# A change to a kernel

A Trainium2 kernel in raw Bass. Each change is traced through the code before it is run; then its result is given, and at the end why.

## The inputs

The reference program's inputs, by name, type and shape:

~~~text
x: float32 [3125, 64]
src: int32 [100000]
dst: int32 [100000]
edge_weight: float32 [100000]
L1_gnn_W_self: float32 [64, 64]
L1_gnn_b_self: float32 [64]
L1_gnn_W_neigh: float32 [64, 64]
L1_gnn_b_neigh: float32 [64]
L2_gnn_Wxz: float32 [3, 64, 64]
L2_gnn_bxz: float32 [64]
L2_gnn_Whz: float32 [3, 64, 64]
L2_gnn_bhz: float32 [64]
L2_gnn_Wxr: float32 [3, 64, 64]
L2_gnn_bxr: float32 [64]
L2_gnn_Whr: float32 [3, 64, 64]
L2_gnn_bhr: float32 [64]
L2_gnn_Wxh: float32 [3, 64, 64]
L2_gnn_bxh: float32 [64]
L2_gnn_Whh: float32 [3, 64, 64]
L2_gnn_bhh: float32 [64]
L3_gnn_qTrans: float32 [64, 64]
L3_gnn_kTrans: float32 [64, 64]
L3_gnn_vTrans: float32 [64, 64]
~~~

## The kernel

This version passes the check below. Parts that the changes do not touch are left out, as marked.

~~~python
import math
from contextlib import ExitStack
import concourse.bass as bass
from concourse import mybir
P = 128
N = 3125
D = 64
E = 100000
HEADS = 4
HD = D // HEADS
T = -(-N // P)
NR = T * P
LAST = N - (T - 1) * P
G = 10
GE = G * P
NG = -(-E // GE)
ECP = NG * G
EDGE_TILES = -(-E // P)
WHOLE_TILES = E // P
REST = E - WHOLE_TILES * P
CHUNK_TILES = -(-ECP // P)
TAIL = 2
OWN_AT = [sum(G - i for i in range(j)) * P for j in range(G + 1)]
CELLS = NR * NR
TILE_CELLS = NR * P
ZEROED_AHEAD = 2
LOAD_EVERY = 2
LOADS_FROM = T - ZEROED_AHEAD
assert NG % 2 and LOADS_FROM + LOAD_EVERY * (T - 1) <= NG
PAD = NR - 1
BANK = 512
CHUNKS = [(c, min(BANK, NR - c)) for c in range(0, NR, BANK)]
PAIRS = T // 2
NPROP = 6
PIECE = 5
# ... lines 36 to 63 left out
def place_rows(eng, k, parts_dram, side, n, placed):
    cols = slice(CHUNKS[n][0], sum(CHUNKS[n]))
    for i, part in enumerate((QPART, KPART)[side]):
        eng.dma_start(rows_of(k)[side][i * HD:(i + 1) * HD, :, cols],
                      parts_dram[part, side, :, :, cols].rearrange("h d n -> d h n")).then_inc(placed[n], 16)
def gnn_layers(nc, x, src, dst, edge_weight, W_self, b_self, W_neigh, b_neigh,
               Wxz, bxz, bhz, Wxh, bxh, bhh, qTrans, kTrans, vTrans, out):
    with ExitStack() as ctx:
        def sb(name, shape, dt, c=ctx):
            return c.enter_context(nc.sbuf_tensor(name, shape, dt))
        table = nc.dram_tensor("table", [CELLS + GE, 2], F32, kind="Internal").ap()
        weights_dram = nc.dram_tensor("weights_dram", [NR * NR], F32, kind="Internal").ap()
        counts_dram = nc.dram_tensor("counts_dram", [NR * NR], F32, kind="Internal").ap()
# ... lines 77 to 93 left out
        parts_dram = nc.dram_tensor("parts_dram", [3, 2, HEADS, HD, NR], BF16, kind="Internal").ap()
        rows_stored, q_placed, k_placed = [[ctx.enter_context(nc.semaphore(f"{name}{n}")) for n in range(len(CHUNKS))]
                                           for name in ("rows_stored", "q_placed", "k_placed")]
        with ExitStack() as c:
            tables_and_products(nc, c, k, sb, table, weights_dram, counts_dram, x, src, dst, edge_weight,
# ... lines 99 to 102 left out
def tiles_of(n):
    c0, w = CHUNKS[n]
    return slice(c0 // P, (c0 + w) // P)
# ... lines 106 to 125 left out
def tables_and_products(nc, c, k, sb, table, weights_dram, counts_dram, x_in, src, dst, edge_weight,
                        W_self, b_self, W_neigh, b_neigh, Wxz, bxz, bhz, Wxh, bxh, bhh, qTrans, kTrans, vTrans,
                        parts_dram, rows_stored, q_placed, k_placed):
    def sem(name):
        return c.enter_context(nc.semaphore(name))
# ... lines 131 to 136 left out
    ZEROS = 2 * NR // 4
# ... lines 138 to 141 left out
    keys, dst_row, dst_tile, w_e = [take([P, ECP], F32) for _ in range(4)]
    parts = take([P, ECP, 6], BF16)
# ... lines 144 to 150 left out
    cells = k["held"][:, 0:2 * NR].rearrange("p (s c two) -> p s c two", c=P, two=2)
    w_whole = k["held"][:, 2 * NR:3 * NR].rearrange("p (q f) -> p q f", q=PIECES)
    w_runs = w_whole[:, :, 0:PIECE * P]
    w_rows = w_runs.rearrange("p q (s c) -> p q s c", c=P)
    zeros = acc[:].rearrange("p t f -> p (t f)")
    take = carver(k["held"][:, 3 * NR:4 * NR])
# ... lines 157 to 165 left out
    tiles_iota, partition = take([P, T], F32), take([P, 1], F32)
# ... lines 167 to 176 left out
    term = sb("term", [P, 4, 2 * D], F32, c)
    halves_sum = sb("halves_sum", [P, D], F32, c)
    gates = (acc, h)
    centred = term[:, :, D:2 * D]
    rest = term[:].rearrange("p t f -> p (t f)")
    squares = c_both[:, 0].rearrange("p q f -> p (q f)")[:, 0:T * D].rearrange("p (t f) -> p t f", f=D)
    piece = [4, PIECE, P]
    ring = ring_area[:].rearrange("p (q j s c) -> p q j s c", q=PIECES, s=PIECE, c=P)
    held = k["held"][:].rearrange("p (q j s c) -> p q j s c", q=PIECES, s=PIECE, c=P)
    kept = kept_area[:].rearrange("p (q j s c) -> p q j s c", q=4, s=PIECE, c=P)
    second = c_both[:, 1].rearrange("p q f -> p (q f)")
    spare = second[:, 0:math.prod(piece)]
    resident = [[held[:, q] for q in range(PIECES)],
                [kept[:, q] for q in range(4)] + [spare.rearrange("p (j s c) -> p j s c", s=PIECE, c=P)]]
    h_t = second[0:D + 1, math.prod(piece):math.prod(piece) + BANK]
    last = c_rows[:, 0]
    row_parts = xs[:, 0].rearrange("p t f -> p (t f)")[:, 0:3 * BANK].bitcast(BF16).rearrange(
        "p (b n c) -> p b n c", b=2, n=3)
    clipped, scale = sb("deg_clipped", [P, 2, T], F32, c), sb("scale", [P, 7, T], F32, c)
    DINV, DIS, NDIS, INV, ROOT, TWICE, CHEB = range(7)
    banks = c.enter_context(nc.psum_tensor("banks", [P, 8, BANK], F32))
    key_row = [banks[:, 3 * b:3 * b + 3].rearrange("p a c -> p (a c)")[:, 0:GE] for b in range(2)]
    numbers = banks[:, 5, GE - 2 * BANK:]
    totals, turned = banks[:, 6:8], banks[:, 3:5]
    in_degrees = slice(8 * G, 8 * G + T)
    own_mask, all_mask = masks[:, 0:GE], masks[:, P:P + GE]
    row_numbers, tile_numbers = numbers[:, 0:P], numbers[:, P:P + T]
    NEAR, WIDE, TURN, SIDES = banks[:, 2], banks[:, 4], banks[0:D, 6], (banks[:, 7], banks[:, 3])
    PROJECTED, VALUES = (banks[:, 2], banks[:, 5]), (banks[:, 7], banks[:, 3])
    NC = len(CHUNKS)
    SMOOTH, SAGE, CHEB1, CHEB2 = (0, 1, 2), 3, 4, 5
    pads_set, edges_landed = sem("pads_set"), sem("edges_landed")
    weights_landed = sem("weights_landed")
    zeros_ready, dummies_zeroed, tiles_zeroed = sem("zeros_ready"), sem("dummies_zeroed"), sem("tiles_zeroed")
    quarter_zeroed = sem("quarter_zeroed")
    small_cleared, small_landed = sem("small_cleared"), sem("small_landed")
    dve_step, pool_step, turned_copied = sem("dve_step"), sem("pool_step"), sem("turned_copied")
    keys_ready = sem("keys_ready")
    raw_ready, edges_turned, edges_read = sem("raw_ready"), sem("edges_turned"), sem("edges_read")
# ... lines 216 to 222 stand in the diff
    later_added, last_found = sem("later_added"), sem("last_found")
    cells_ready, carry_step, carry_ready = sem("cells_ready"), sem("carry_step"), sem("carry_ready")
    body_landed, tail_landed = sem("body_landed"), sem("tail_landed")
    groups_landed, slots_free = sem("groups_landed"), sem("slots_free")
    scratch_read, counts_kept = sem("scratch_read"), sem("counts_kept")
    kept_out_stored, tail_stored, deg_summed = sem("kept_out_stored"), sem("tail_stored"), sem("deg_summed")
    turned_ready = sem("turned_ready")
    half_landed = [sem(f"half_landed{f}") for f in range(2)]
    cells_landed, w_split, c_split = sem("cells_landed"), sem("w_split"), sem("c_split")
    var_ready_a, std_ready_a = sem("var_ready_a"), sem("std_ready_a")
    w_stored, c_stored = sem("w_stored"), [sem(f"c_stored{b}") for b in range(2)]
    FILLED = CHUNK_TILES - 1
    LAST_ROWS = WHOLE_TILES - FILLED * P
    halves = (slice(0, 2 * PIECE), slice(2 * PIECE, T))
    assert {n for n in FIRST_STREAMED} | {KEPT[1], NC - 1} == set(range(NC)) and 4 * (NC - 1) == T - 1
    sums_ready, sums_read = sem("sums_ready"), sem("sums_read")
    post_filled, post_read = sem("post_filled"), sem("post_read")
    side_turned, side_copied = sem("side_turned"), sem("side_copied")
    side_filled, side_read = sem("side_filled"), sem("side_read")
    xs_ready, consts_set, post_step = sem("xs_ready"), sem("consts_set"), sem("post_step")
    var_ready, std_ready = sem("var_ready"), sem("std_ready")
    deg_ready, root_ready = sem("deg_clipped_ready"), sem("deg_root_ready")
    gate_ready, gate_done = sem("gate_ready"), sem("gate_done")
    piece_landed = [sem(f"piece_landed{q}") for q in range(PIECES)]
    piece_used = [sem(f"piece_used{q}") for q in range(PIECES)]
    kept_landed = [[sem(f"kept_landed{r}_{q}") for q in range(PIECES)] for r in range(len(KEPT))]
    last_landed = sem("last_landed")
    h_ready, h_turned, h_copied = sem("h_ready_c"), sem("h_turned_c"), sem("h_copied_c")
    projected, values_made, values_copied = sem("projected"), sem("values_made"), sem("values_copied")
    parts_step, parts_ready = sem("parts_step"), sem("parts_ready")
    def streams(prop):
        return (FIRST_STREAMED, SECOND_STREAMED)[prop] if prop < 2 else STREAMED
    def order_of(prop):
        return SECOND_ORDER if prop == 1 else tuple(range(NC))
    def all_blocks():
        return [(prop, n) for prop in range(NPROP) for n in order_of(prop)]
    def begun(prop, n):
        return 4 * n if prop == 1 and n <= NC - 2 else 0
    def source_order(prop, n):
# ... lines 262 to 273 left out
            return True, late[-1]
        return False, [s for s in source_order(prop, n) if s // PIECE == q][-1]
    def reads_ring(prop, n):
        return n in streams(prop) or (prop, n) == (1, NC - 2)
    loaded, released, counts = {}, {}, [[0, 0] for q in range(PIECES)]
    latest = [None] * PIECES
    for g, (prop, n) in enumerate(all_blocks()):
        if not reads_ring(prop, n):
            continue
        for q in pieces_of(prop, n):
            if n in streams(prop):
                loaded[prop, n, q] = (counts[q][0], latest[q])
                counts[q][0] += 1
            if last_of_piece(prop, n, q) == (False, source_order(prop, n)[-1]):
                latest[q] = (sums_ready, g + 1)
            else:
                counts[q][1] += 1
                released[prop, n, q] = True
                latest[q] = (piece_used[q], counts[q][1])
    def loads_of(n):
        return (1, SAGE) if n == KEPT[0] else (0, SAGE)
    def side_number(prop, n):
        return (prop - SAGE) * NC + n
    def turned_beside(prop, n):
        following = (prop, n + 1) if n + 1 < NC else (prop + 1, 0)
        return following if prop > 1 and following[0] in (SAGE, CHEB1) else None
    def sums_bank(g):
        prop, n = all_blocks()[g]
        return 2 + n if prop == 1 and 1 <= n <= NC - 2 else g % 2
    with nc.Block() as block:
        @block.sync
        def _(sp):
            for tile, dram, landed in ((src_i, src, edges_landed), (dst_i, dst, edges_landed),
                                       (w_raw, edge_weight, weights_landed)):
                sp.dma_start(tile[:, 0:FILLED], dram[0:FILLED * P * P].rearrange("(c t e) -> t c e", t=P, e=P)
                             ).then_inc(landed, 16)
            sp.wait_ge(pads_set, 3)
            for tile, dram, landed in ((src_i, src, edges_landed), (dst_i, dst, edges_landed),
                                       (w_raw, edge_weight, weights_landed)):
                sp.dma_start(tile[0:LAST_ROWS, FILLED],
# ... lines 314 to 319 stand in the diff
                     (self_in[:], W_self), (neigh_in[:, 0], W_neigh), (neigh_in[:, 1], W_neigh),
                     (k["qk"][:, 0:D], qTrans), (k["qk"][:, D:2 * D], kTrans), (k["v"][:], vTrans)]
            for g, w in enumerate((Wxz, Wxh)):
                cols = slice(g * D, (g + 1) * D)
                small += [(k["cheb0"][0:D, cols], w[0]), (cheb2_in[:, cols], w[2])]
                for half in range(2):
                    rows = slice(half * D, (half + 1) * D)
                    small += [(k["cheb1"][rows, cols], w[1]), (k["cheb2"][rows, cols], w[2])]
            for to, frm in small:
                sp.dma_start(to, frm).then_inc(small_landed, 16)
            row = slice(D, D + 1)
            for to, frm in ((k["w_self"][row, :], b_self), (bias_in[row, 0:D], b_neigh),
# ... lines 332 to 337 stand in the diff
            sp.wait_ge(scratch_read, 1)
            for prop in range(NPROP):
                dram = counts_dram if prop < SAGE else weights_dram
                for n in order_of(prop):
                    if prop == 0 and n < NC - 2:
                        tiles_stored(tiles_of(n).stop - 1)
                    if prop == 0 and n == NC - 2:
                        tiles_stored(KEPT_OUT - 1)
                    if n in streams(prop):
                        if prop == 1 and n == 0:
                            sp.wait_ge(kept_out_stored, 16)
                        tiles = 3 if prop == 0 and n == NC - 2 else 4
                        for q in pieces_of(prop, n):
                            free = loaded[prop, n, q][1]
                            if free:
                                sp.wait_ge(free[0], free[1])
                            part = slice(max(begun(prop, n) - q * PIECE, 0), PIECE)
                            sp.dma_start(ring[:, q, 0:tiles, part], piece_of(dram, n, q, tiles)[:, :, part]
                                         ).then_inc(piece_landed[q], 16)
                    elif n in KEPT and prop in loads_of(n):
                        r = KEPT.index(n)
                        if prop == 1:
                            sp.wait_ge(w_split, T + 1)
                            sp.wait_ge(counts_kept, 3)
                            sp.wait_ge(deg_summed, 2)
                            sp.wait_ge(w_stored, 16 * (T + 1))
                            sp.wait_ge(tail_stored, 16)
                        elif prop:
                            sp.wait_ge(sums_ready, NC * (prop - 1) + n + 1)
                        else:
                            sp.wait_ge(xs_ready, NC)
                        for q in range(PIECES):
                            if prop == 0 and q == PIECES - 1:
                                sp.wait_ge(c_stored[1], 16 * PAIRS)
                            sp.dma_start(resident[r][q], piece_of(dram, n, q)).then_inc(kept_landed[r][q], 16)
                    elif n == NC - 1 and prop == SAGE:
                        sp.wait_ge(sums_ready, NC * (prop - 1) + n + 1)
                        sp.dma_start(c_both[:, 0, :, 0:PIECE * P],
                                     by_tile(dram)[T - 1].rearrange("p (q f) -> p q f", q=PIECES)).then_inc(last_landed, 16)
        @block.scalar
        def _(act):
            act.wait_ge(zeros_ready, 1)
            act.wait_ge(edges_landed, 16 * 6)
            blocks = table[0:CELLS].rearrange("(t p c) two -> t p (c two)", p=P, c=NR)
            act.dma_start(table[CELLS:CELLS + GE].rearrange("(p j) two -> p (j two)", p=P),
                          zeros[:, 0:2 * G]).then_inc(dummies_zeroed, 16)
            def zero_tile(t):
                for quarter in range(4):
# ... lines 386 to 395 stand in the diff
                act.wait_ge(group_started, start)
                zero_tile(t)
            act.wait_ge(var_ready_a, 1)
            nc.scalar.activation(stat[:, 2], stat[:, 1], ACT.Sqrt).then_inc(std_ready_a, 1)
            whole = table[0:CELLS].rearrange("(d p f) two -> d p (f two)", d=T, p=P)
            for done in (w_stored, *c_stored):
                act.sem_inc(done, 16)
            def load(t):
                need = act.value_load(load_need[0:1, bass.ds(t, 1)], min_val=1, max_val=NG)
                act.wait_ge(groups_landed, need)
                act.dma_start(cells[:].rearrange("p s c two -> p (s c two)"),
                              whole[bass.ds(t, 1)].rearrange("a p f -> (a p) f")).then_inc(cells_landed, 16)
            def split(t, b, n):
                act.wait_ge(cells_landed, 16 * t + 16)
                act.wait_ge(w_stored, 16 * t + 16)
                act.wait_ge(c_stored[b], 16 * n + 16)
                for s in range(T):
                    ins = nc.scalar.activation(w_rows[:, s // PIECE, s % PIECE], cells[:, s, :, 0], ACT.Copy,
                                               accum_out=deg_parts[:, s, bass.ds(t, 1)])
                ins.then_inc(w_split, 1)
                nc.scalar.copy(c_both[:, b, :, 0:PIECE * P], cells[:, :, :, 1].rearrange("p (q s) c -> p q (s c)", q=PIECES)
                               ).then_inc(c_split, 1)
            def store(t, b, at_need=True):
                if at_need:
                    start = act.value_load(store_need[0:1, bass.ds(t, 1)], min_val=1, max_val=NG)
                    act.wait_ge(groups_landed, start)
                for matrix, tile, done in ((counts_dram, c_both[:, b, :, 0:PIECE * P], c_stored[b]),
                                           (weights_dram, w_runs, w_stored)):
                    act.dma_start(by_tile(matrix)[bass.ds(t, 1)].rearrange("a p (q f) -> (a p) q f", q=PIECES), tile
                                  ).then_inc(done, 16)
            def split_done(t):
                act.wait_ge(w_split, t + 1)
                act.wait_ge(c_split, t + 1)
            load(0)
            split(0, 0, 0)
            def pass_on(q, j):
                t = 4 * q + j
                split_done(t)
                load(t + 1)
# ... lines 435 to 442 left out
            nc.scalar.copy(k["w_neigh"][:], turned[:, 0, 0:D]).then_inc(turned_copied, 1)
            nc.scalar.copy(k["w_self"][0:D, :], turned[0:D, 0, D:2 * D]).then_inc(turned_copied, 1)
# ... lines 445 to 454 left out
            nc.scalar.copy(w_runs, cells[:, :, :, 0].rearrange("p (q s) c -> p q (s c)", q=PIECES)).then_inc(w_split, 1)
# ... lines 456 to 458 left out
            for f, half in enumerate(halves):
                act.dma_start(cells[:, half].rearrange("p s c two -> p (s c two)"),
# ... lines 461 to 467 left out
            for f, half in enumerate(halves):
                act.wait_ge(half_landed[f], 16)
                qs = slice(half.start // PIECE, half.stop // PIECE)
                nc.scalar.copy(w_runs[:, qs], cells[:, half, :, 0].rearrange("p (q s) c -> p q (s c)", s=PIECE)
# ... lines 472 to 487 left out
            def copy_h(n):
# ... lines 489 to 492 left out
                nc.scalar.copy(h_t[0:D, 0:w], TURN[:, 0:w]).then_inc(h_copied, 1)
            def copy_values(n):
                ts = tiles_of(n)
                act.wait_ge(values_made, n + 1)
                nc.scalar.copy(acc[:, ts], VALUES[n % 2][:, 0:CHUNKS[n][1] // P * D].rearrange("p (t f) -> p t f", f=D)
                               ).then_inc(values_copied, 1)
            def copy_turned(prop, n):
# ... lines 500 to 503 left out
                nc.scalar.copy(h_t[0:D, 0:w], TURN[:, 0:w]).then_inc(side_copied, 1)
            for prop in range(1, NPROP):
                for place, n in enumerate(order_of(prop)):
# ... lines 507 to 521 left out
                    nc.scalar.copy(y_t[:, g % 2, 0:w], banks[:, sums_bank(g), 0:w]).then_inc(sums_read, 1)
# ... lines 523 to 532 left out
        def _(dve):
# ... lines 534 to 538 left out
            nc.vector.memset(src_i[:, FILLED], PAD).then_inc(pads_set, 1)
            nc.vector.memset(dst_i[:, FILLED], PAD).then_inc(pads_set, 1)
            nc.vector.memset(w_raw[:, FILLED], 0.0).then_inc(pads_set, 1)
            nc.vector.memset(zeros, 0.0).then_inc(zeros_ready, 1)
            link(nc.vector.memset(ones_f[:], 1.0))
            nc.vector.memset(k["deg_in"][:], 0.0)
            nc.vector.memset(k["x"][:, T - 1, :], 0.0).then_inc(small_cleared, 1)
            nc.vector.memset(ones_bf[:], 1.0).then_inc(small_cleared, 1)
            nc.vector.memset(zero_bf[:], 0.0).then_inc(small_cleared, 1)
            nc.vector.memset(masks[:, P:P + GE], 1.0).then_inc(masks_set, 1)
            nc.vector.memset(parts[:], 0.0).then_inc(parts_cleared, 1)
            dve.wait_ge(edges_landed, 16 * 6)
            link(nc.vector.tensor_scalar(high_i[:], dst_i[:], P.bit_length() - 1, None, ALU.logical_shift_right))
            nc.vector.tensor_scalar(low_i[:], src_i[:], P - 1, None, ALU.bitwise_and)
            link(nc.vector.tensor_tensor(keys_raw[:], src_i[:], dst_i[:], ALU.add))
            link(nc.vector.scalar_tensor_tensor(keys_raw[:], high_i[:], float(TILE_CELLS - P), keys_raw[:],
                                                ALU.mult, ALU.add))
            nc.vector.scalar_tensor_tensor(keys_raw[:], low_i[:], float(NR - 1), keys_raw[:],
                                           ALU.mult, ALU.add).then_inc(keys_ready, 1)
            nc.vector.tensor_copy(high_raw[:], high_i[:]).then_inc(raw_ready, 1)
            link(nc.vector.tensor_scalar(dst_i[:], dst_i[:], P - 1, None, ALU.bitwise_and))
            nc.vector.tensor_copy(low_raw[:], dst_i[:]).then_inc(raw_ready, 1)
            def edges_of(to, banks, n):
                dve.wait_ge(edges_turned, n)
                nc.vector.tensor_copy(to[:], banks[:].rearrange("p a r -> p (a r)")[:, 0:ECP]).then_inc(edges_read, 1)
                dve.wait_ge(edges_read, n)
            edges_of(dst_tile, totals, 1)
            of_groups = dst_tile[:].rearrange("p (g j) -> p g j", j=G)
            nc.vector.tensor_reduce(extremes[:, 0], of_groups, AX.X, ALU.max)
            nc.vector.tensor_reduce(extremes[:, 1], of_groups, AX.X, ALU.min).then_inc(extremes_ready, 1)
            edges_of(keys, turned, 2)
            nc.vector.tensor_copy(keys_now[:].rearrange("p b j -> p (b j)"), keys[:, 0:2 * G]).then_inc(first_keys, 1)
            edges_of(dst_row, totals, 3)
            dve.wait_ge(pool_step, 8)
            nc.vector.tensor_copy(masks[:, 0:P], not_before[:]).then_inc(masks_set, 1)
            nc.vector.tensor_copy(row_numbers, rows_iota[:]).then_inc(masks_set, 1)
            dve.wait_ge(extremes_turned, 1)
            nc.vector.tensor_reduce(group_extremes[:, 0:1], turned[0:NG, 1, 0:P], AX.X, ALU.max)
            link(nc.vector.tensor_reduce(group_extremes[:, 1:2], turned[0:NG, 1, P:2 * P], AX.X, ALU.min))
            nc.vector.tensor_scalar(uses[:, 1], tiles_iota[0:NG, :], group_extremes[:, 0:1], group_less[0:NG, :],
# ... lines 579 to 585 stand in the diff
            nc.vector.tensor_reduce(tile_uses[:, 1:2], turned[0:T, 1, 2 * P:2 * P + NG], AX.X, ALU.min
                                    ).then_inc(extremes_ready, 1)
            nc.vector.tensor_scalar(schedule[:, 0], tiles_iota[0:1, :], float(LOAD_EVERY), float(LOADS_FROM),
                                    ALU.mult, ALU.add)
            nc.vector.tensor_scalar(schedule[:, 1], tiles_iota[0:1, :], float(1 - ZEROED_AHEAD), None, ALU.add)
            link(nc.vector.memset(load_at[:, T:T + 1], float(NG)))
            dve.wait_ge(extremes_turned, 3)
            link(nc.vector.tensor_tensor(load_at[:, 0:T], turned[0:1, 1, 0:T], schedule[:, 0], ALU.max))
            nc.vector.tensor_copy(load_need[:], load_at[:, 0:T]).then_inc(needs_ready, 1)
            nc.vector.tensor_scalar(store_need[:], load_at[:, 1:T + 1], 1.0, float(NG), ALU.add, ALU.min
                                    ).then_inc(needs_ready, 1)
            nc.vector.scalar_tensor_tensor(zero_need[:], turned[0:1, 1, P:P + T], float(NG + 1), schedule[:, 1],
                                           ALU.add, ALU.min).then_inc(needs_ready, 1)
            nc.vector.tensor_copy(tile_numbers, tiles_iota[:]).then_inc(masks_set, 1)
            dve.wait_ge(masks_set, 4)
            def compare_tail(g, b):
                for i in range(TAIL):
                    ins = nc.vector.scalar_tensor_tensor(
                        equal_tail[:, b, i, :], key_row[b], keys[:, bass.ds(g * G - TAIL + i, 1)], all_mask,
                        ALU.is_equal, ALU.mult, accum_out=later_tail[:, b, i:i + 1])
                ins.then_inc(tail_compared, 1)
            def compare_own(g, b, more=True, first=False):
                for j in range(G):
                    ins = nc.vector.scalar_tensor_tensor(
                        equal[b][:, OWN_AT[j]:OWN_AT[j + 1]], key_row[b][:, j * P:GE], keys[:, bass.ds(g * G + j, 1)],
                        own_mask[:, 0:GE - j * P], ALU.is_equal, ALU.mult, accum_out=later[:, b, j:j + 1])
                if more:
                    ins = nc.vector.tensor_copy(keys_now[:, b], keys[:, bass.ds((g + 2) * G, G)])
                ins.then_inc(compared, 1)
# ... lines 615 to 621 stand in the diff
                                        dst_row[:, edges].unsqueeze(2).to_broadcast([P, G, P]), ALU.is_equal)
                nc.vector.tensor_tensor(is_tile[:, b], tile_numbers.unsqueeze(1).to_broadcast([P, G, T]),
                                        dst_tile[:, edges].unsqueeze(2).to_broadcast([P, G, T]), ALU.is_equal
                                        ).then_inc(equal_ready, 1)
            def choose_cells(g, b, slot, final=False):
                dve.wait_ge(slots_free, g + 1)
                at = bass.ds(slot, 1)
                sums_of = amount[:, at].rearrange("p a j two -> p (a j) two")
                dve.wait_ge(totals_ready, g + 1)
                sums = totals[:, b, 0:8 * G].rearrange("p (j c) -> p j c", c=8)[:, :, 0:6]
                nc.vector.tensor_tensor(k["deg_in"][:], k["deg_in"][:], totals[:, b, in_degrees], ALU.add
                                        ).then_inc(degrees_added, 1)
                nc.vector.tensor_reduce(sums_of, sums.rearrange("p j (two n) -> p j two n", n=3), AX.X, ALU.add
                                        ).then_inc(totals_free, 1)
                tail = slice(G - TAIL, G)
                if not final:
                    dve.wait_ge(totals_free, g + 3)
                    nc.vector.scalar_tensor_tensor(
                        carried[:], later[:, b, tail].unsqueeze(2).to_broadcast([P, TAIL, 2]), 1.0,
                        sums_of[:, tail], ALU.is_equal, ALU.mult).then_inc(carry_step, 1)
                    dve.wait_ge(tail_compared, g + 1)
                    dve.wait_ge(carry_step, 5 * g + 1)
                    nc.vector.tensor_tensor(later[:, b, tail], later[:, b, tail], later_tail[:, 1 - b], ALU.add
                                            ).then_inc(later_added, 1)
                    dve.wait_ge(later_added, g + 1)
                nc.vector.scalar_tensor_tensor(last_rel[:], later[:, b], 1.0, keys_rel[:, b], ALU.is_equal, ALU.mult
                                               ).then_inc(last_found, 1)
                dve.wait_ge(last_found, g + 1)
                nc.vector.tensor_tensor(cell[:, at].rearrange("p a j -> p (a j)"), last_rel[:], dummy[:], ALU.add).then_inc(cells_ready, 1)
                if not final:
                    for n in range(3):
                        part = carried_parts[:, :, :, n]
                        ins = nc.vector.tensor_copy(part, carried[:])
                        if n < 2:
                            ins.then_inc(carry_step, 1)
                            dve.wait_ge(carry_step, 5 * g + 2 * n + 2)
                            nc.vector.tensor_tensor(carried[:], carried[:], part, ALU.subtract).then_inc(carry_step, 1)
                            dve.wait_ge(carry_step, 5 * g + 2 * n + 3)
                    ins.then_inc(carry_ready, 1)
            dve.sem_inc(totals_free, 2)
            dve.sem_inc(slots_free, SLOTS)
# ... lines 663 to 694 left out
            row = slice(D, D + 1)
            link(nc.vector.tensor_tensor(k["cheb0"][0:D, :], k["cheb0"][0:D, :], cheb2_in[:], ALU.subtract))
# ... lines 697 to 711 left out
            dve.sem_inc(scratch_read, 1)
# ... lines 713 to 757 left out
            def keep_counts(n):
# ... lines 759 to 765 left out
                for f, half in enumerate(halves):
                    dve.wait_ge(half_landed[f], 16)
                    qs = slice(half.start // PIECE, half.stop // PIECE)
# ... lines 769 to 785 left out
            def split_rows(n):
# ... lines 787 to 791 left out
                for i in range(3):
                    part = row_parts[:, n % 2, i, 0:w]
                    if i == 2:
                        nc.vector.tensor_copy(part, left).then_inc(parts_ready, 1)
                        break
                    nc.vector.tensor_copy(part, left).then_inc(parts_step, 1)
                    dve.wait_ge(parts_step, 4 * n + 2 * i + 1)
                    nc.vector.tensor_tensor(rest[:, 0:w], left, part, ALU.subtract).then_inc(parts_step, 1)
# ... lines 800 to 802 left out
            for prop in range(NPROP):
                for place, n in enumerate(order_of(prop)):
# ... lines 805 to 811 left out
                    if g == 0:
                        dve.wait_ge(tiles_zeroed, T)
# ... lines 814 to 847 left out
                    elif prop == CHEB1:
# ... lines 849 to 855 left out
                        for f, part in enumerate(gates):
                            cols = slice(f * D, f * D + D)
                            ins = nc.vector.tensor_tensor(part[:, ts], side[:, :, cols], term[:, 0:tiles, cols], ALU.add)
                        ins.then_inc(side_read, 1)
                        dve.wait_ge(side_read, m + 1)
                    else:
# ... lines 862 to 864 left out
                        for f, part in enumerate(gates):
                            ins = nc.vector.tensor_tensor(part[:, ts], part[:, ts], term[:, 0:tiles, f * D:f * D + D],
# ... lines 867 to 872 left out
                        dve.sem_inc(h_ready, 1)
# ... lines 874 to 877 left out
        def _(pe):
            pe.wait_ge(pool_step, 2)
            def turn_edges(tile, banks):
                for n in range(CHUNK_TILES):
                    ins = nc.tensor.transpose(banks[:, n // 4, n % 4 * P:(n % 4 + 1) * P], tile[:, n], k["ident"][:])
                ins.then_inc(edges_turned, 1)
            pe.wait_ge(raw_ready, 1)
            turn_edges(high_raw, totals)
# ... lines 886 to 888 left out
            pe.wait_ge(edges_read, 1)
            turn_edges(low_raw, totals)
            pe.wait_ge(edges_read, 2)
# ... lines 892 to 895 left out
            pe.wait_ge(edges_read, 3)
            turn_edges(w_raw, totals)
# ... lines 898 to 910 left out
            pe.wait_ge(edges_read, 4)
            def add_up(g, b, carry=True):
                pe.wait_ge(totals_free, g + 1)
                nc.tensor.matmul(totals[:, b, 0:in_degrees.stop], zero_bf[:], zero_bf[:, 0:in_degrees.stop], start=True, stop=False,
                                 skip_group_check=True)
                pe.wait_ge(equal_ready, g + 1)
                for m in range(G):
                    sums = totals[:, b, 8 * m:8 * m + 6]
# ... lines 919 to 922 left out
                for j in range(G):
                    ins = nc.tensor.matmul(totals[:, b, in_degrees], is_row[:, b, j, :], is_tile[:, b, j, :], start=False,
                                           stop=True, skip_group_check=True)
                if carry:
                    pe.wait_ge(carry_ready, g)
                    for m in range(G):
                        for i in range(TAIL):
                            ins = nc.tensor.matmul(totals[:, b, 8 * m:8 * m + 6], equal_tail[:, b, i, m * P:(m + 1) * P],
                                                   carried_parts[:, i].rearrange("p two n -> p (two n)"), start=False,
# ... lines 932 to 1064 left out
                            if g == 1:
                                pe.wait_ge(consts_set, 1)
                                pe.wait_ge(turned_copied, 2)
                            if g == NC * 2:
                                pe.wait_ge(consts_set, 2)
                            if g:
                                by_nodes(g - 1)
                            if prop in (SAGE, CHEB1):
                                beside(prop, n)
                            if turned_beside(prop, n):
                                turn_h(*turned_beside(prop, n))
                            if prop == CHEB2 and n >= 2:
                                turn_next(n - 2)
                        if prop == CHEB2 and n >= 2 and i == later:
                            project(n - 2)
                    for s in beside_first(n):
                        if prop == 0 and put_off(n, s):
                            ins = second_beside(n, s, rows_for(s))
                            if (prop, n, s // PIECE) in released and last_of_piece(prop, n, s // PIECE) == (True, s):
                                ins.then_inc(piece_used[s // PIECE], 1)
            by_nodes(NC * NPROP - 1)
            for n in (NC - 2, NC - 1):
                turn_next(n)
                project(n)
        @block.gpsimd
        def _(pool):
            pool.wait_ge(dve_step, 1)
            nc.gpsimd.affine_select(out=k["ident"][:], in_=ones_f[:], compare_op=ALU.is_equal, fill=0.0, base=0,
                                    pattern=[[-1, P]], channel_multiplier=1).then_inc(pool_step, 1)
            nc.gpsimd.affine_select(out=not_before[:], in_=ones_f[:], compare_op=ALU.is_ge, fill=0.0, base=0,
                                    pattern=[[1, P]], channel_multiplier=-1).then_inc(pool_step, 1)
            nc.gpsimd.iota(rows_iota[:], pattern=[[1, P]], base=0, channel_multiplier=0,
                           allow_small_or_imprecise_dtypes=True).then_inc(pool_step, 1)
            nc.gpsimd.iota(tiles_iota[:], pattern=[[1, T]], base=0, channel_multiplier=0,
                           allow_small_or_imprecise_dtypes=True).then_inc(pool_step, 1)
            nc.gpsimd.iota(landed_count[:], pattern=[[1, 1]], base=1, channel_multiplier=1,
                           allow_small_or_imprecise_dtypes=True).then_inc(pool_step, 1)
            nc.gpsimd.iota(group_less[:], pattern=[[1, 1]], base=-NG, channel_multiplier=1,
                           allow_small_or_imprecise_dtypes=True).then_inc(pool_step, 1)
            nc.gpsimd.iota(dummy[:], pattern=[[P, G]], base=CELLS, channel_multiplier=1,
# ... lines 1105 to 1121 stand in the diff
                for j in columns:
                    nc.gpsimd.indirect_dma_start(
                        out=table, out_offset=bass.IndirectOffsetOnAxis(ap=cell[:, slot, j:j + 1], axis=0),
                        in_=amount[:, slot, j, :], in_offset=None, compute_op=ALU.add).then_inc(landed, 16)
            BODY = G - TAIL
            def begin(g):
                pool.wait_ge(cells_ready, g + 1)
                pool.sem_inc(group_started, 1)
                need = pool.value_load(zeroed_need[0:1, bass.ds(g, 1)], min_val=1, max_val=T)
                pool.wait_ge(tiles_zeroed, need)
            def previous_landed(g):
                pool.wait_ge(tail_landed, 16 * TAIL * g)
                pool.sem_inc(groups_landed, 1)
                pool.sem_inc(slots_free, 1)
            def group(g, slot):
                begin(g)
                pool.wait_ge(body_landed, 16 * BODY * g)
                pool.sem_inc(group_taken, 1)
                scatter(slot, range(TAIL), body_landed)
                previous_landed(g)
                scatter(slot, range(TAIL, BODY), body_landed)
                scatter(slot, range(BODY, G), tail_landed)
            begin(0)
            pool.sem_inc(group_taken, 1)
            scatter(SLOTS - 1, range(BODY), body_landed)
            scatter(SLOTS - 1, range(BODY, G), tail_landed)
            with pool.Fori(0, ROUNDS) as o:
                for slot in range(SLOTS):
                    group(SLOTS * o + 1 + slot, slot)
            for g in range(SLOTS * ROUNDS + 1, NG - 1):
                group(g, (g - 1) % SLOTS)
            rest = EDGE_TILES - (NG - 1) * G
            begin(NG - 1)
            pool.wait_ge(body_landed, 16 * BODY * (NG - 1))
            pool.sem_inc(group_taken, 1)
            scatter((NG - 2) % SLOTS, range(rest), body_landed)
            previous_landed(NG - 1)
            pool.wait_ge(body_landed, 16 * (BODY * (NG - 1) + rest))
            pool.sem_inc(groups_landed, 1)
            pool.wait_ge(sums_ready, NC * CHEB2 + KEPT[0] + 1)
            for n, (c0, w) in enumerate(CHUNKS):
                cols = slice(c0, c0 + w)
                pool.wait_ge(parts_ready, n + 1)
                pool.dma_start(parts_dram[:, :, :, :, cols].rearrange("i w h d n -> (w h d) i n"), row_parts[:, n % 2, :, 0:w]
# ... lines 1166 to 1171 left out
def attention_layer(nc, c, k, sb, counts_dram, parts_dram, rows_stored, q_placed, k_placed, out):
    def sem(name):
        return c.enter_context(nc.semaphore(name))
# ... lines 1175 to 1181 left out
    o_t = sb("o_t", [P, NR], F32, c)
    den = sb("den", [P, T, HEADS], F32, c)
    zero_row = sb("zero_row_d", [1, BANK], BF16, c)
    banks = c.enter_context(nc.psum_tensor("banks_d", [P, 8, BANK], F32))
# ... lines 1186 to 1199 left out
    out_parts = (slice(0, 4 * (T // 8)), slice(4 * (T // 8), T))
# ... lines 1201 to 1213 left out
    pairs = (slice(0, 2), slice(2, 4))
    LOOPED = (T - 2) // RING * RING
    with nc.Block() as block:
        @block.sync
        def _(sp):
            def load(ci, width, t):
                rows = by_tile(counts_dram)[t].rearrange("p (s c) -> p s c", c=P)[:, bass.ds(4 * ci, width)]
                sp.wait_ge(counts_turned, ci * T + t + 1)
                sp.dma_start(count[:, t % RING, 0:width], rows).then_inc(count_landed[t % RING], 16)
            for t in range(T):
                load(0, 4, t)
                n = t - RING + 1
                if AHEAD <= n + AHEAD < len(CHUNKS):
                    sp.wait_ge(rows_stored[n + AHEAD], 16)
                    place_rows(sp, k, parts_dram, 1, n + AHEAD, k_placed)
                n = t - RING - 1
                if 1 <= n < len(CHUNKS):
                    place_rows(sp, k, parts_dram, 0, n, q_placed)
            with sp.Fori(1, SC) as ci:
# ... lines 1233 to 1236 left out
            for f, ts in enumerate(out_parts):
                sp.wait_ge(out_ready, f + 1)
                full = slice(ts.start, min(ts.stop, T - 1))
                sp.dma_start(out[full.start * P:full.stop * P].rearrange("(t p) f -> p t f", p=P), tmp[:, full]
                             ).then_inc(out_stored, 16)
            sp.dma_start(out[(T - 1) * P:N], tmp[0:LAST, T - 1]).then_inc(out_stored, 16)
            sp.wait_ge(out_stored, 48)
        @block.scalar
        def _(act):
# ... lines 1246 to 1248 left out
            for f in range(2):
                act.sem_inc(scores_read[f], 1)
            def chunk(ci, width):
                W = columns(width)
                def exps(t, j, n, u):
# ... lines 1254 to 1258 left out
                    nc.scalar.copy(by_head[:, j, :, 0:HD],
# ... lines 1260 to 1264 left out
        def _(dve):
# ... lines 1266 to 1272 left out
            dve.sem_inc(weighted, 2)
            dve.sem_inc(acc_read, 1)
# ... lines 1275 to 1319 left out
        def _(pool):
# ... lines 1321 to 1323 left out
            nc.gpsimd.memset(o_t[:, N_SCORED:NR], 0.0).then_inc(v_cleared, 1)
            pool.wait_ge(v_cleared, 3)
            def chunk(ci, width):
                W = columns(width)
                def clip(t, j, n, u):
                    for f in (1, 0):
                        pool.wait_ge(scores_read[f], u + 2)
                        pool.sem_inc(clipping, 1)
# ... lines 1332 to 1336 left out
        def _(pe):
# ... lines 1338 to 1340 left out
            pe.sem_inc(counts_turned, RING)
            pe.sem_inc(values_added, RING)
# ... lines 1343 to 1388 left out
            def chunk(ci, width, next_width, first=False):
# ... lines 1390 to 1399 left out
                pe.sem_inc(acc_full, 1)
# ... lines 1401 to 1430 left out
~~~

## The check

Each version is built for the chip and then run in the instruction-level simulator with its race detector on. The run must end, and the outputs must be finite and agree with the reference within bounds. A version can fail by a data race, a semaphore race, a deadlock, NaN or inf, wrong values, a read of memory that it has not written, or a refusal by the build. The simulator fills memory that was never written with NaN and refuses most reads of bytes that still belong to an earlier tile. The race detector takes semaphore waits and drains, with what follows from them, as order. Queue order serves between TensorE's matmuls and transposes, except in the row-tile case below; on another engine it does not order a compute instruction's write after an earlier compute instruction's read, whatever the distance. It also counts as data races, when nothing orders them, two engines on one PSUM bank and 32-partition quadrant, reads included; two matmuls from different row tiles of one tiling mode into one bank and quadrant; and two Pool instructions in which different Q7 cores both read or both write the same 16 partitions, the cores being counted from each operand's start partition. A wait on an engine's compute instruction covers its earlier compute instructions. Most reads of SBUF or PSUM bytes last written under another tensor's name are refused, padding included.

## Change 1, to the kernel above

~~~diff
--- before.py
+++ after.py
@@ -216,7 +216,9 @@
     extremes_ready, extremes_turned = sem("extremes_ready"), sem("extremes_turned")
     needs_ready, group_started, group_taken = sem("needs_ready"), sem("group_started"), sem("group_taken")
     row_ready, first_keys = sem("row_ready"), sem("first_keys")
-    parts_cleared, weights_parted = sem("parts_cleared"), sem("weights_parted")
+    parts_cleared, ones_parted = sem("parts_cleared"), sem("ones_parted")
+    weights_cast, weights_left = sem("weights_cast"), sem("weights_left")
+    first_zeroed = sem("first_zeroed")
     masks_set, compared, tail_compared = sem("masks_set"), sem("compared"), sem("tail_compared")
     equal_ready, degrees_added = sem("equal_ready"), sem("degrees_added")
     totals_ready, totals_free = sem("totals_ready"), sem("totals_free")
@@ -314,6 +316,12 @@
                              dram[FILLED * P * P:WHOLE_TILES * P].rearrange("(t e) -> t e", e=P)).then_inc(landed, 16)
                 sp.dma_start(tile[LAST_ROWS:LAST_ROWS + 1, FILLED, 0:REST],
                              dram[WHOLE_TILES * P:E].rearrange("(a e) -> a e", a=1)).then_inc(landed, 16)
+            sp.wait_ge(zeros_ready, 1)
+            for t in range(ZEROED_AHEAD):
+                for quarter in range(4):
+                    cols = slice(quarter * ZEROS, (quarter + 1) * ZEROS)
+                    sp.dma_start(table[0:CELLS].rearrange("(t p c) two -> t p (c two)", p=P, c=NR)[t, :, cols], zeros
+                                 ).then_inc(first_zeroed, 16)
             sp.wait_ge(small_cleared, 3)
             small = [(k["x"][:, 0:T - 1, :], x_in[0:(T - 1) * P].rearrange("(t p) f -> p t f", p=P)),
                      (k["x"][0:LAST, T - 1, :], x_in[(T - 1) * P:N]),
@@ -332,6 +340,8 @@
                             (k["cheb0"][row, 0:D], bxz), (bias_in[row, D:2 * D], bhz),
                             (k["cheb0"][row, D:2 * D], bxh), (bias_in[row, 2 * D:3 * D], bhh)):
                 sp.dma_start(to, frm.rearrange("(a f) -> a f", a=1)).then_inc(small_landed, 16)
+            sp.wait_ge(first_zeroed, 64 * ZEROED_AHEAD)
+            sp.sem_inc(tiles_zeroed, ZEROED_AHEAD)
             def tiles_stored(last_tile):
                 for t in (last_tile - 1, last_tile):
                     sp.wait_ge(c_stored[t % 2], 16 * (t // 2 + 2))
@@ -386,10 +396,19 @@
                     cols = slice(quarter * ZEROS, (quarter + 1) * ZEROS)
                     act.dma_start(blocks[bass.ds(t, 1), :, cols].rearrange("a p c -> (a p) c"), zeros
                                   ).then_inc(quarter_zeroed, 16)
-                act.wait_ge(quarter_zeroed, 64 * t + 64)
+                act.wait_ge(quarter_zeroed, 64 * t - 64 * (ZEROED_AHEAD - 1))
                 act.sem_inc(tiles_zeroed, 1)
-            for t in range(ZEROED_AHEAD):
-                zero_tile(t)
+            act.wait_ge(edges_turned, 4)
+            turned_weights = totals.rearrange("p a r -> p (a r)")[:, 0:ECP]
+            nc.scalar.copy(w_e[:], turned_weights).then_inc(weights_cast, 1)
+            act.wait_ge(parts_cleared, 1)
+            nc.scalar.copy(parts[:, :, 0], turned_weights).then_inc(weights_cast, 1)
+            act.wait_ge(weights_cast, 2)
+            act.sem_inc(edges_read, 1)
+            for n in range(1, 3):
+                act.wait_ge(weights_left, n)
+                nc.scalar.copy(parts[:, :, n], w_e[:]).then_inc(weights_cast, 1)
+            act.wait_ge(tiles_zeroed, ZEROED_AHEAD)
             act.wait_ge(needs_ready, 4)
             with act.Fori(ZEROED_AHEAD, T) as t:
                 start = act.value_load(zero_need[0:1, bass.ds(t, 1)], min_val=1, max_val=T)
@@ -579,7 +598,6 @@
                                     ALU.is_le, ALU.mult)
             nc.vector.tensor_scalar(uses[:, 0], tiles_iota[0:NG, :], group_extremes[:, 1:2], landed_count[0:NG, :],
                                     ALU.is_ge, ALU.mult).then_inc(extremes_ready, 1)
-            edges_of(w_e, totals, 4)
             dve.wait_ge(extremes_turned, 2)
             nc.vector.tensor_scalar(zeroed_need[:], turned[0:1, 1, 0:NG], 1.0, None, ALU.add).then_inc(needs_ready, 1)
             nc.vector.tensor_reduce(tile_uses[:, 0:1], turned[0:T, 1, P:P + NG], AX.X, ALU.max)
@@ -615,7 +633,8 @@
                 dve.wait_ge(row_ready, g + 2 if more else NG)
                 edges = bass.ds(g * G, G)
                 if first:
-                    dve.wait_ge(weights_parted, 7)
+                    dve.wait_ge(ones_parted, 2)
+                    dve.wait_ge(weights_cast, 4)
                 nc.vector.tensor_copy(parts_g[:, b], parts[:, edges, :])
                 nc.vector.tensor_tensor(keys_rel[:, b], keys[:, edges], dummy[:], ALU.subtract)
                 nc.vector.tensor_tensor(is_row[:, b], row_numbers.unsqueeze(1).to_broadcast([P, G, P]),
@@ -1105,17 +1124,14 @@
                            allow_small_or_imprecise_dtypes=True).then_inc(pool_step, 1)
             nc.gpsimd.iota(partition[:], pattern=[[0, 1]], base=0, channel_multiplier=1,
                            allow_small_or_imprecise_dtypes=True).then_inc(pool_step, 1)
-            def part(ins, n):
-                ins.then_inc(weights_parted, 1)
-                pool.wait_ge(weights_parted, n)
             pool.wait_ge(parts_cleared, 1)
-            part(nc.gpsimd.memset(parts[:, 0:WHOLE_TILES, 3:4], 1.0), 1)
-            part(nc.gpsimd.tensor_scalar(parts[:, WHOLE_TILES, 3:4], partition[:], float(REST), None, ALU.is_lt), 2)
-            pool.wait_ge(edges_read, 4)
-            for n in range(3):
-                part(nc.gpsimd.tensor_copy(parts[:, :, n], w_e[:]), 2 * n + 3)
-                if n < 2:
-                    part(nc.gpsimd.tensor_tensor(w_e[:], w_e[:], parts[:, :, n], ALU.subtract), 2 * n + 4)
+            nc.gpsimd.memset(parts[:, 0:WHOLE_TILES, 3:4], 1.0).then_inc(ones_parted, 1)
+            pool.wait_ge(ones_parted, 1)
+            nc.gpsimd.tensor_scalar(parts[:, WHOLE_TILES, 3:4], partition[:], float(REST), None, ALU.is_lt
+                                    ).then_inc(ones_parted, 1)
+            for n in range(2):
+                pool.wait_ge(weights_cast, n + 2)
+                nc.gpsimd.tensor_tensor(w_e[:], w_e[:], parts[:, :, n], ALU.subtract).then_inc(weights_left, 1)
             pool.wait_ge(needs_ready, 4)
             pool.wait_ge(dummies_zeroed, 16)
             def scatter(slot, columns, landed):
~~~

### Trace

1. Hunks in order.
 - Semaphores: `weights_parted` goes; `ones_parted`, `weights_cast`, `weights_left` and `first_zeroed` come.
 - SP: eight DMAs from `zeros` to table tiles 0 and 1, counted on `first_zeroed`.
 - SP: after the small loads it waits for `64 * ZEROED_AHEAD` and adds 2 to `tiles_zeroed`.
 - ScalarE: `zero_tile` has a new wait value, the two unrolled calls go, and it copies `totals` (banks 6, 7) into `w_e` and `parts[:, :, 0]`, then `w_e` into parts 1 and 2. It also adds 1 to `edges_read`.
 - VectorE: `edges_of(w_e, totals, 4)` goes; the first group waits on `ones_parted` 2 and `weights_cast` 4.
 - Pool: keeps the ones column and the two subtractions; its copies go.

2. Constants. T = 25, NR = 3200, GE = 1280, NG = 79, ECP = 790, CHUNK_TILES = 7, ZEROS = 1600. `zeros` is T * D = 1600 fp32 wide. A destination `[t, :, cols]` is [128, 1600], and four quarters make the 6400 values per row. Shapes agree.

3. Does the SP zeroing run from valid data? `sp.wait_ge(zeros_ready, 1)` follows VectorE's memset, which stands before VectorE's `edges_landed` wait. `pads_set` 3, needed by SP earlier, is also incremented before it. No cycle arises, and the source is written.

4. Counts of zeroing. `first_zeroed` gets 8 * 16 = 128 and SP waits for 64 * 2 = 128, the full sum. The Trainium skill's DMA page says that only full increments show landed data; here every transfer has to finish. `tiles_zeroed` goes 0 to 2. ScalarE waits for 2 before its loop, so its increments come after SP's. In the loop t = 2 waits for 128 - 64 = 64, t = 3 for 128, t = 12 for 704, t = 24 for 1472. Four DMAs per trip from zero give 64, 128, 704 (11 trips) and 1472 (23 trips). `tiles_zeroed` ends at 2 + 23 = 25 = T. All counts agree.

5. Can Pool scatter into tile 0 or 1 early? `begin` waits for `tiles_zeroed` at need >= 1. The first value above 0 is SP's 2, posted after both tiles landed. VectorE's `tiles_zeroed, T` wait guards the later reuse of `acc`, and ScalarE's chain includes SP's reads through its wait for 2. Ordered.

6. PSUM source. PE turns `w_raw` into `totals` after `edges_read` 3 and posts `edges_turned` 4. Seven transposes write 896 columns, of which 790 are read. VectorE's last read of these banks posted `edges_read` 3 before PE wrote. ScalarE reads after 4. Could PE overwrite or collide in banks 6 and 7? `add_up` stands behind `pe.wait_ge(edges_read, 4)`, and ScalarE posts that after `act.wait_ge(weights_cast, 2)`, hence after both PSUM reads completed. VectorE first reads `totals` again after `totals_ready`. The bank question closes.

7. Does the new fourth incrementer of `edges_read` allow a wait to be met wrongly? Waits for 1, 2 and 3 concern VectorE's increments. ScalarE's increment needs `edges_turned` 4, and that needs PE's wait for `edges_read` 3. So value 3 is always VectorE's, and 4 always ScalarE's.

8. Did PE's wait for 4 also protect VectorE accesses before the removed `edges_of`? Those are the `row_numbers` write in bank 5 and the `group_extremes` reads in `turned`. They precede an `extremes_ready` increment, attached to the `uses` instruction, and a wait on an engine's compute instruction covers its earlier compute instructions. PE's exact uses (lines 898 to 910) are left out, but VectorE later waits for `extremes_turned` 2, whose producing transposes need `uses`. VectorE's reads after the removed line were never covered by value 4. No printed line loses its cover.

9. Weight split protocol. ScalarE copy to `w_e`: cast 1; copy to part 0 after `parts_cleared`: cast 2. Pool n = 0 waits for 2, writes `w_e`, left 1. ScalarE waits for 1, writes part 1, cast 3. Pool n = 1 waits for 3, so ScalarE's read of `w_e` is done; it writes `w_e`, left 2. ScalarE waits for 2, writes part 2, cast 4. VectorE waits for 4. Each write of `w_e` is after the previous reader, and no wait is circular. Pool reaches its first wait needing only `parts_cleared`, and ScalarE needs only `parts_cleared` and `edges_turned` 4.

10. Values. Part 0 is the bf16 rounding of the same fp32 number that goes into `w_e`; ScalarE computes in fp32 and a Copy keeps it. The remainders are formed as before. Pool's operands are SBUF only; ScalarE reads PSUM and writes SBUF, both legal.

11. Ones column. Pool memset of `parts[:, 0:781, 3:4]`, wait for `ones_parted` 1, then column 781 with `partition`, count 2. The wait for 1 also covers the earlier iota of `partition`. All operands start at partition 0, so Q7 cores stay on their own 16. ScalarE may write `parts[:, :, 0]` at the same time: byte offsets 12e and 12e + 6, two bytes each, are disjoint. VectorE waits for `ones_parted` 2 before copying `parts_g`.

12. Deadlock over the longer ScalarE prologue. `dummies_zeroed` is issued before it. `needs_ready` 4 comes from VectorE, which no longer has its own wait for `edges_turned` 4 there. PE's `edges_read` 4 needs ScalarE copies, which need only earlier PE work and VectorE's `parts_cleared`. SP's `tiles_zeroed` post waits only on its own DMAs, after `small_cleared` 3. The first group's VectorE wait for cast 4 needs Pool subtractions, which stand before Pool's `needs_ready` wait. No cycle.

13. Semaphores grow by three; the printed ones come to about 130, below the 256 on the core, of which some are reserved.

14. Weighing. The riskiest new access is ScalarE's read of banks 6 and 7 beside PE, closed by `act.wait_ge(weights_cast, 2)` before `act.sem_inc(edges_read, 1)`. Next is `w_e` shared by ScalarE and Pool, closed by the `weights_left` and `weights_cast` alternation. The residue is PE's unprinted lines 898 to 910. The forecast is a pass.

Verdict before the run: it passes the check (chance of passing: 84 in 100).

### Result

The version passed the check. It also gave the right result on a Trainium2 chip.

## Why change 1 passed

A near version failed with a semaphore race:

~~~text
SemaphoreRace: Activation (I-436) increments semaphore 126:tiles_zeroed from 2 to 3 and is not ordered after Pool (I-7478)'s wait for it >= 1, which can be met by SP (I-99) (incremented it to 2) and also by this update: on hardware the wait may pass after either.
~~~

From that version to this one:

~~~diff
--- before.py
+++ after.py
@@ -409,4 +409,5 @@
                 act.wait_ge(weights_left, n)
                 nc.scalar.copy(parts[:, :, n], w_e[:]).then_inc(weights_cast, 1)
+            act.wait_ge(tiles_zeroed, ZEROED_AHEAD)
             act.wait_ge(needs_ready, 4)
             with act.Fori(ZEROED_AHEAD, T) as t:
~~~

The easiest place to break is `tiles_zeroed`, which this change gives two incrementing engines. SP zeroes tiles 0 and 1, waits for `64 * ZEROED_AHEAD` = 128 on `first_zeroed`, and adds 2. ScalarE's loop starts at t = 2 and adds 1 per tile. Pool's `begin` waits only for a count.

`act.wait_ge(tiles_zeroed, ZEROED_AHEAD)` before the `Fori` keeps this right. ScalarE's first increment cannot come until SP has posted its 2, so Pool's wait for >= 1 can be met first only by SP.

The near version lacks exactly that line. Its message says Activation (I-436) raises `tiles_zeroed` from 2 to 3, not ordered after Pool (I-7478)'s wait for >= 1, which SP (I-99) can also meet. ScalarE's own `group_started` wait does not order them: for t = 2 `zero_need` is at most 1, and `begin` does `pool.sem_inc(group_started, 1)` before its `tiles_zeroed` wait. `needs_ready` says nothing of SP's zeroing. By the code, ScalarE's count could then admit Pool's accumulating scatter while SP's zero writes to tiles 0 and 1 were in flight; that outcome on a chip is not run.

The rule that a wait which different increments can meet, the later one ordered after neither the wait nor the increments it counted, is a semaphore race comes from the check and the message.

The trace in hindsight. Step 4 decided it: "ScalarE waits for 2 before its loop, so its increments come after SP's." Step 5 used that to show that SP's 2 is the first value above 0. The recounts hold: 8 * 16 = 128 on `first_zeroed`, 64 * 23 = 1472 at t = 24, and 2 + 23 = 25 = T.

Step 14 ranks the `totals` reads as riskiest, while the near version's run points to `tiles_zeroed`. Steps 8 and 14 left PE's unprinted lines open. The result settles that doubt for this program, as do the checked values for step 10's claim about ScalarE's copies.

To carry over. When part of a counted job moves to another engine while both engines increment the same semaphore, check that the second engine's first increment is ordered after the first one's share, or after any wait which that share meets, since a third engine's wait for a low count could otherwise be met by either.
